# A change to a kernel

A Trainium2 kernel in raw Bass. Each change is traced through the code before it is run; then its result is given, and at the end why.

## The inputs

From the reference program:

~~~python
kernel_name = 'mk_xattn_ffn_d1_seqx_r8_ed7b4d'
~~~

The reference program's inputs, by name, type and shape:

~~~text
x: float32 [2, 512, 128]
ctx_1024: float32 [2, 32, 128]
L0_xattn_Wq: float32 [128, 128]
L0_xattn_bq: float32 [128]
L0_xattn_Wk: float32 [128, 128]
L0_xattn_bk: float32 [128]
L0_xattn_Wv: float32 [128, 128]
L0_xattn_bv: float32 [128]
L0_xattn_Wo: float32 [128, 128]
L0_xattn_bo: float32 [128]
L0_ffn_gate_weight: float32 [32, 128]
L0_ffn_e_score_correction_bias: float32 [32]
L0_ffn_experts_gate_up: float32 [32, 128, 128]
L0_ffn_experts_down: float32 [32, 128, 64]
L0_ffn_shared_gate_w: float32 [128, 128]
L0_ffn_shared_up_w: float32 [128, 128]
L0_ffn_shared_down_w: float32 [128, 128]
~~~

## The kernel

This version passes the check below. Parts that the changes do not touch are left out, as marked.

~~~python
from contextlib import ExitStack
import concourse.bass as bass
from concourse import mybir
F32 = mybir.dt.float32
F32R = mybir.dt.float32r
BF16 = mybir.dt.bfloat16
ALU = mybir.AluOpType
ACT = mybir.ActivationFunctionType
AXIS_X = mybir.AxisListType.X
P = 128
B = 2
SEQ = 512
TPB = SEQ // P
T = B * SEQ
HEADS, HD, KEYS = 16, 8, 32
HPG = P // KEYS
HG = HEADS // HPG
VE_W = HPG * HD + HPG
EXPERTS, GROUPS, TOP_GROUPS, TOP_K = 32, 8, 4, 6
EPG = EXPERTS // GROUPS
ROUTE_SCALE = 2.5
INTER = 64
PAIRS = EXPERTS // 2
W_GU, W_D = 2 * P, P
W_PAIR = W_GU + W_D
UNITS = B * (PAIRS + 1)
K = 3
LAG = 3
STEADY = 11
NEAR = (8, 6)
FAR = tuple(PAIRS - n for n in NEAR)
RING = NEAR[0] + 1
H_BUFS = 3
DVE_HIGH = (1, 2, 3, 4, 5)
RAW_DOWN = (UNITS - B, UNITS - 1)
def weighted_at(n):
    first, last = PAIRS + 1, PAIRS + NEAR[1] + 1
    if first <= n <= last:
        return tuple(m for m in (n - 1, n) if m >= first and (m < n or n == last))
    return (n,) if n < UNITS - 1 else ()
WARM = 9
SLOTS = 18
PARTS = 2
W_CUTS = [0, 3, 6, 11, PAIRS + 1]
EPS = 1e-5
SENTINEL = -3.0e38
TAKEN = 3.0e38
SMALL = [("ctx4T", B * P), ("wk", P), ("wq", P), ("bq", 1), ("bk", 1),
         ("wv", P), ("wo", P), ("bv", P), ("bo", P), ("gate", EXPERTS), ("ebias", EXPERTS)]
def columns(names):
    at, where = 0, {}
    for name, n in names:
        where[name] = (at, at + n)
        at += n
    return where, at
SMALL_AT, SMALL_W = columns(SMALL)
SMALL_CUTS = [0, SMALL_AT["wv"][0], SMALL_W]
def xattn_moe(nc, x_tok, small_in, weights_in, route_rows, out_t):
    ctx = ExitStack()
    with ctx:
        def sb(name, shape, dt=F32):
            return ctx.enter_context(nc.sbuf_tensor(name, shape, dt))
        def sem(name):
            return ctx.enter_context(nc.semaphore(name))
        routes = sb("routes", [P, SLOTS * SEQ])
        x, xn, xb, att, y = (routes[:, n * T:(n + 1) * T] for n in range(5))
        probs = routes[:, 5 * T:(5 + HG) * T].rearrange("p (b g s) -> p b g s", b=B, g=HG)
        small = sb("small", [P, SMALL_W])
        raw_w = sb("raw_w", [P, (PAIRS + 1) * W_PAIR])
        def part(name):
            return small[:, SMALL_AT[name][0]:SMALL_AT[name][1]]
        eps_col = sb("eps_col", [P, 1])
        act_scratch = sb("act_scratch", [P, 1])
        warm = sb("warm", [P, SEQ], BF16)
        ident = sb("ident", [P, P])
        head_of_row = sb("head_of_row", [P, HEADS])
        local_head = sb("local_head", [P, HPG, HD])
        neg_pick = sb("neg_pick", [P, HG, P])
        neg_pick_r = sb("neg_pick_r", [P, HG, P], F32R)
        pick = xn[0:PARTS * EXPERTS, 0:NEAR[0] * P]
        pick_r = sb("pick_r", [PARTS * EXPERTS, NEAR[0] * P], F32R)
        k_hi = sb("k_hi", [P, B * KEYS], F32R)
        k_lo = sb("k_lo", [P, B * KEYS])
        kblk_hi = sb("kblk_hi", [P, B, HEADS, KEYS], F32R)
        kblk_lo = sb("kblk_lo", [P, B, HEADS, KEYS], F32R)
        v_rep = sb("v_rep", [P, B, P])
        v_ext = sb("v_ext", [P, B, HG, VE_W])
        wq_hi = sb("wq_hi", [P, P], F32R)
        wq_lo = sb("wq_lo", [P, P], F32R)
        stats = sb("stats", [P, B * TPB, 6])
        mv = sb("mv", [P, B * TPB, 2])
        std = sb("std", [P, B * TPB])
        rstd = sb("rstd", [P, B * TPB])
        xn_hi = sb("xn_hi", [P, T], F32R)
        xn_lo = sb("xn_lo", [P, T], F32R)
        q_hi = sb("q_hi", [P, T], F32R)
        q_lo = sb("q_lo", [P, T], F32R)
        smax = sb("smax", [P, B * TPB, P])
        smax_t = sb("smax_t", [P, T], F32R)
        rden = sb("rden", [P, B * TPB, HG, HPG])
        att_t = sb("att_t", [P, T])
        stats2 = sb("stats2", [P, B * TPB, 6])
        mv2 = sb("mv2", [P, B * TPB, 2])
        rstd2 = sb("rstd2", [P, B * TPB])
        minus_half = sb("minus_half", [P, TPB])
        var_eps = sb("var_eps", [P, B * TPB])
        yn = sb("yn", [P, T])
        yn_hi = sb("yn_hi", [P, T], F32R)
        yn_lo = sb("yn_lo", [P, T], F32R)
        gate_hi = sb("gate_hi", [P, EXPERTS], F32R)
        gate_lo = sb("gate_lo", [P, EXPERTS], F32R)
        score_t = sb("score_t", [EXPERTS, T])
        sfc = sb("sfc", [P, B, TPB, EXPERTS])
        g_pad = GROUPS + TOP_GROUPS
        e_pad = EXPERTS + 8 - TOP_K
        g_max = sb("g_max", [P, B, TPB, g_pad])
        g_top = sb("g_top", [P, B, TPB, 8])
        g_mark = sb("g_mark", [P, B, TPB, g_pad])
        masked = sb("masked", [P, B, TPB, e_pad])
        e_top = sb("e_top", [P, B, TPB, 8])
        e_mark = sb("e_mark", [P, B, TPB, e_pad])
        chosen = sb("chosen", [P, B, TPB, EXPERTS])
        ch_sum = sb("ch_sum", [P, B, TPB])
        comb = sb("comb", [P, B, TPB, EXPERTS])
        comb_t = sb("comb_t", [PARTS * EXPERTS, SEQ], F32R)
        comb_rows = sb("comb_rows", [EXPERTS, T])
        w_hi = [sb(f"w_hi{p}", [P, W_PAIR], F32R) for p in range(PAIRS + 1)]
        w_lo = [sb(f"w_lo{p}", [P, W_PAIR], F32R) for p in range(PAIRS + 1)]
        nmr = sb("nmr", [P, B * TPB])
        nmr2 = sb("nmr2", [P, B * TPB])
        act_g = [sb(f"act_g{j}", [P, SEQ]) for j in range(2)]
        h = [sb(f"h{j}", [P, SEQ]) for j in range(H_BUFS)]
        h_hi = [q_hi[:, j * SEQ:(j + 1) * SEQ] for j in range(2)]
        h_lo = [q_lo[:, j * SEQ:(j + 1) * SEQ] for j in range(2)]
        result = att_t
        def high_weight_at(pair):
            if pair in DVE_HIGH:
                return w_hi_dve_ready, DVE_HIGH.index(pair) + 1
            return w_hi_ready, pair + 1 - len([p for p in DVE_HIGH if p < pair])
        def ring_at(n):
            return W_PAIR + n % RING * SEQ
        def gu(n):
            return raw_w[:, ring_at(n):ring_at(n) + SEQ]
        def split_under(n):
            return (ring_at(n) + SEQ - 1) // W_PAIR + 1
        bank = [ctx.enter_context(nc.psum_tensor(f"bank{i}", [P, SEQ], F32)) for i in range(8)]
        k_ps, v_ps = bank[6], bank[5]
        xn_bank = [bank[0], bank[3]]
        q_bank = [bank[2], bank[1]]
        smax_bank = [bank[0], bank[1]]
        shift_bank = [[bank[4], bank[5], bank[2], bank[3]], [bank[5], bank[2], bank[3], bank[6]]]
        sum_bank = [[bank[0], bank[4]], [bank[1], bank[5]]]
        att_bank = [[bank[0], bank[4]], [bank[1], bank[1]]]
        proj_bank = [[bank[0], bank[4]], [bank[1], bank[1]]]
        yn_bank = [[bank[0], bank[4]], [bank[1], bank[1]]]
        router_bank = [bank[7], bank[7]]
        acc = [bank[0], bank[1]]
        gate_bank = [bank[2], bank[4]]
        up_bank = [bank[6], bank[3]]
        spread_bank = bank[5]
        def per_batch(name):
            return [sem(f"{name}_b{b}") for b in range(B)]
        x_in = per_batch("x_in")
        small_in_s = [sem(f"small_in{n}") for n in range(2)]
        w_in = [sem(f"w_in{n}") for n in range(len(W_CUTS) - 1)]
        rows_out = per_batch("rows_out")
        routes_in = [[sem(f"routes_in_b{b}_{i}") for i in range(FAR[b])] for b in range(B)]
        out_done = sem("out_done")
        eps_set = sem("eps_set")
        warm_set = sem("warm_set")
        ident_set = sem("ident_set")
        heads_set = sem("heads_set")
        neg_pick_set = sem("neg_pick_set")
        smax_set = sem("smax_set")
        pads_set = sem("pads_set")
        pick_set = sem("pick_set")
        xb_ready = per_batch("xb_ready")
        pool_step = sem("pool_step")
        kblk_hi_ready = per_batch("kblk_hi_ready")
        kblk_lo_ready = per_batch("kblk_lo_ready")
        vext_ready = per_batch("vext_ready")
        rstd2_ready = per_batch("rstd2_ready")
        w_lo_ready = sem("w_lo_ready")
        gu_pool_ready = sem("gu_pool_ready")
        h_lo_ready = sem("h_lo_ready")
        table = sem("table")
        std_ready = per_batch("std_ready")
        k_hi_ready = sem("k_hi_ready")
        xn_act_ready = per_batch("xn_act_ready")
        xn_hi_ready = per_batch("xn_hi_ready")
        q_hi_ready = per_batch("q_hi_ready")
        smax_t_ready = per_batch("smax_t_ready")
        probs_ready = per_batch("probs_ready")
        w_hi_ready = sem("w_hi_ready")
        w_hi_dve_ready = sem("w_hi_dve_ready")
        att_t_ready = per_batch("att_t_ready")
        yn_ready = per_batch("yn_ready")
        yn_hi_ready = per_batch("yn_hi_ready")
        sigmoid_ready = per_batch("sigmoid_ready")
        comb_hi_ready = sem("comb_hi_ready")
        comb_rows_ready = per_batch("comb_rows_ready")
        silu_ready = sem("silu_ready")
        up_read = sem("up_read")
        h_hi_ready = sem("h_hi_ready")
        result_ready = [sem(f"result_ready{n}") for n in range(3)]
        vec_step = sem("vec_step")
        var_ready = per_batch("var_ready")
        nmr_ready = per_batch("nmr_ready")
        xn_dve_ready = sem("xn_dve_ready")
        kv_read = sem("kv_read")
        small_hi_ready = sem("small_hi_ready")
        xn_lo_ready = per_batch("xn_lo_ready")
        q_lo_ready = per_batch("q_lo_ready")
        smax_ready = per_batch("smax_ready")
        att_ready = per_batch("att_ready")
        y_ready = per_batch("y_ready")
        var2_ready = per_batch("var2_ready")
        nmr2_ready = per_batch("nmr2_ready")
        yn_lo_ready = per_batch("yn_lo_ready")
        comb_ready = per_batch("comb_ready")
        comb_lo_ready = sem("comb_lo_ready")
        gu_ready = sem("gu_ready")
        h_ready = sem("h_ready")
        last_gu_ready = sem("last_gu_ready")
        kv_done = sem("kv_done")
        xn_t_done = per_batch("xn_t_done")
        q_done = per_batch("q_done")
        score_done = per_batch("score_done")
        smax_t_done = per_batch("smax_t_done")
        score_t_done = per_batch("score_t_done")
        av_done = [[sem(f"av_done_b{b}_{half}") for half in range(2)] for b in range(B)]
        att_t_done = per_batch("att_t_done")
        proj_done = per_batch("proj_done")
        yn_t_done = per_batch("yn_t_done")
        logits_done = per_batch("logits_done")
        score_back = per_batch("score_back")
        comb_rows_done = per_batch("comb_rows_done")
        gate_done = sem("gate_done")
        up_done = sem("up_done")
        spread_done = sem("spread_done")
        down_done = sem("down_done")
        def unit(n):
            return (0, n) if n <= PAIRS else (1, (n - PAIRS) % (PAIRS + 1))
        def routed(n):
            return unit(n)[1] > 0
        def ahead(n):
            return 0 < n <= K
        def spread_out(n):
            b, pair = unit(n)
            return 0 < pair <= NEAR[b]
        def gated_at(n):
            return (gu_pool_ready, n) if ahead(n) else (gu_ready, 1 if n == 0 else n - K + 1)
        def product_of(n):
            return h[n % H_BUFS][:] if routed(n) else gu(n)
        def tile_of(tensor, b, t, w=P):
            i = b * TPB + t
            return tensor[:, i * w:(i + 1) * w]
        def row(tensor, b):
            return tensor[:, b * SEQ:(b + 1) * SEQ]
        def stretch(tensor, b, lo, hi):
            return tensor[:, b * SEQ + lo * P:b * SEQ + hi * P]
        def slot(s):
            return routes[:, s * SEQ:(s + 1) * SEQ]
        SLOTS_OF = [list(range(10, 10 + FAR[0])), [1, 3, 5, 7, 9, 6, 8, 0, 2, 4] + list(range(10, FAR[1]))]
        def keys_of(keys, b):
            return keys[:, b * KEYS:(b + 1) * KEYS].bitcast(F32).unsqueeze(1).broadcast_to([P, HEADS, KEYS])
        def router_scores(b):
            return router_bank[b][:, SEQ // 2:SEQ // 2 + TPB * EXPERTS].rearrange("p (t e) -> p t e", t=TPB)
        def group_marks(b):
            return router_bank[b][:, 0:TPB * GROUPS].rearrange("p (t g) -> p t g", t=TPB)
        def chosen_scale(b):
            return router_bank[b][:, TPB * GROUPS:TPB * GROUPS + TPB]
        def chosen_inverse(b):
            return router_bank[b][:, TPB * GROUPS + TPB:TPB * GROUPS + 2 * TPB]
        def head_mask():
            return head_of_row[:].unsqueeze(2).broadcast_to([P, HEADS, KEYS])
        block = ctx.enter_context(nc.Block())
        @block.sync
        def _(sp):
            for n in range(2):
                sp.dma_start(row(x, n), x_tok[:, n * SEQ:(n + 1) * SEQ]).then_inc(x_in[n], 16)
                lo, hi = SMALL_CUTS[n:n + 2]
                sp.dma_start(small[:, lo:hi], small_in[:, lo:hi]).then_inc(small_in_s[n], 16)
# ... lines 284 to 286 left out
            def rows(b):
                sp.wait_ge(comb_rows_ready[b], 1)
                sp.dma_start(row(route_rows, b), row(comb_rows, b)).then_inc(rows_out[b], 16)
                sp.wait_ge(rows_out[b], 16)
            def routes_of(b, i):
                pair = NEAR[b] + 1 + i
                for j in range(2):
                    expert = 2 * (pair - 1) + j
                    sp.dma_start(slot(SLOTS_OF[b][i])[j * INTER:(j + 1) * INTER, :],
                                 route_rows[expert:expert + 1, b * SEQ:(b + 1) * SEQ].broadcast_to([INTER, SEQ])
                                 ).then_inc(routes_in[b][i], 16)
            rows(0)
# ... lines 299 to 301 left out
            for i, s in enumerate(SLOTS_OF[1]):
                if s in SLOTS_OF[0]:
                    sp.wait_ge(h_ready, NEAR[0] + 1 + SLOTS_OF[0].index(s))
                routes_of(1, i)
            sp.wait_ge(result_ready[0], 1)
# ... lines 307 to 309 left out
            sp.wait_ge(out_done, 16 * 3)
        @block.gpsimd
        def _(pool):
            steps = [0]
            def step(ins):
                steps[0] += 1
                ins.then_inc(pool_step, 1)
                pool.wait_ge(pool_step, steps[0])
            nc.gpsimd.memset(eps_col[:], EPS).then_inc(eps_set, 1)
            nc.gpsimd.memset(warm[:], 0.0).then_inc(warm_set, 1)
            step(nc.gpsimd.memset(ident[:], 0.0))
            nc.gpsimd.affine_select(out=ident[:], in_=ident[:], compare_op=ALU.not_equal, fill=1.0, base=0,
                                    pattern=[[-1, P]], channel_multiplier=1).then_inc(ident_set, 1)
            step(nc.gpsimd.memset(head_of_row[:], 1.0))
            step(nc.gpsimd.affine_select(out=head_of_row[:], in_=head_of_row[:], compare_op=ALU.is_ge, fill=0.0,
                                         base=0, pattern=[[-HD, HEADS]], channel_multiplier=1))
            nc.gpsimd.affine_select(out=head_of_row[:], in_=head_of_row[:], compare_op=ALU.is_ge, fill=0.0,
                                    base=HD - 1, pattern=[[HD, HEADS]], channel_multiplier=-1).then_inc(heads_set, 1)
            step(nc.gpsimd.memset(local_head[:], 1.0))
            step(nc.gpsimd.affine_select(out=local_head[:], in_=local_head[:], compare_op=ALU.is_ge, fill=0.0,
                                         base=0, pattern=[[-KEYS, HPG], [0, HD]], channel_multiplier=1))
            step(nc.gpsimd.affine_select(out=local_head[:], in_=local_head[:], compare_op=ALU.is_ge, fill=0.0,
                                         base=KEYS - 1, pattern=[[KEYS, HPG], [0, HD]], channel_multiplier=-1))
            step(nc.gpsimd.memset(neg_pick[:], -1.0))
            nc.gpsimd.affine_select(out=neg_pick_r[:].rearrange("p g (h k) -> p g h k", h=HPG),
                                    in_=neg_pick[:].rearrange("p g (h k) -> p g h k", h=HPG),
                                    compare_op=ALU.is_equal, fill=0.0, base=0,
                                    pattern=[[-HPG, HG], [-1, HPG], [0, KEYS]],
                                    channel_multiplier=1).then_inc(neg_pick_set, 1)
            step(nc.gpsimd.memset(minus_half[:], -0.5))
            nc.gpsimd.memset(smax[:], 0.0).then_inc(smax_set, 1)
            def keys_high(b):
                nc.gpsimd.tensor_tensor(kblk_hi[:, b], keys_of(k_hi, b), head_mask(),
                                        ALU.mult).then_inc(kblk_hi_ready[b], 1)
            def keys_low(b):
                pool.wait_ge(kv_read, 1)
                nc.gpsimd.tensor_tensor(kblk_lo[:, b], keys_of(k_lo, b), head_mask(),
                                        ALU.mult).then_inc(kblk_lo_ready[b], 1)
            def values(b):
                pool.wait_ge(kv_read, 2)
                mask = local_head[:].rearrange("p h d -> p (h d)").unsqueeze(1).broadcast_to([P, HG, HPG * HD])
                nc.gpsimd.tensor_tensor(v_ext[:, b, :, 0:HPG * HD],
                                        v_rep[:, b].rearrange("p (g c) -> p g c", g=HG), mask,
                                        ALU.mult).then_inc(vext_ready[b], 1)
                nc.gpsimd.tensor_copy(v_ext[:, b, :, HPG * HD:VE_W],
                                      local_head[:, :, 0].unsqueeze(1).broadcast_to([P, HG, HPG])
                                      ).then_inc(vext_ready[b], 1)
            def with_bias(b):
                pool.wait_ge(small_in_s[1], 16)
                pool.wait_ge(x_in[b], 16)
                nc.gpsimd.tensor_tensor(row(xb, b).rearrange("p (t f) -> p t f", t=TPB),
                                        row(x, b).rearrange("p (t f) -> p t f", t=TPB),
                                        part("bo").unsqueeze(1).broadcast_to([P, TPB, P]),
                                        ALU.add).then_inc(xb_ready[b], 1)
            def low_weights(pair):
                pool.wait_ge(*high_weight_at(pair))
                nc.gpsimd.tensor_tensor(w_lo[pair][:], raw_w[:, pair * W_PAIR:(pair + 1) * W_PAIR],
                                        w_hi[pair][:].bitcast(F32), ALU.subtract).then_inc(w_lo_ready, 1)
            def deviation(b, lo, hi, count):
                v = slice(b * TPB + lo, b * TPB + hi)
                pool.wait_ge(var2_ready[b], count)
                nc.gpsimd.tensor_tensor(rstd2[:, v], var_eps[:, v], minus_half[:, lo:hi],
                                        ALU.pow).then_inc(rstd2_ready[b], 1)
            def gated(n):
                pool.wait_ge(silu_ready, n + 1)
                pool.wait_ge(up_read, n)
                nc.gpsimd.tensor_tensor(gu(n), gu(n), act_g[n % 2][:], ALU.mult).then_inc(gu_pool_ready, 1)
            def low_part(n):
                pool.wait_ge(h_hi_ready, n + 1)
                nc.gpsimd.tensor_tensor(h_lo[n % 2], product_of(n), h_hi[n % 2].bitcast(F32),
                                        ALU.subtract).then_inc(h_lo_ready, 1)
            pool.wait_ge(heads_set, 1)
            pool.wait_ge(k_hi_ready, 1)
            pool.wait_ge(xn_dve_ready, 2)
            keys_high(0)
            keys_low(0)
            values(0)
            keys_high(1)
            keys_low(1)
            with_bias(0)
            values(1)
            with_bias(1)
            nc.gpsimd.memset(g_max[:], SENTINEL).then_inc(pads_set, 1)
            nc.gpsimd.memset(masked[:], SENTINEL).then_inc(pads_set, 1)
            for pair in range(10):
                low_weights(pair)
            deviation(0, 0, 2, 1)
            deviation(0, 2, 4, 2)
            for pair in range(10, 13):
                low_weights(pair)
            pool.wait_ge(xn_t_done[1], 1)
            step(nc.gpsimd.memset(pick, 0.0))
            step(nc.gpsimd.affine_select(out=pick, in_=pick, compare_op=ALU.not_equal, fill=1.0, base=0,
                                         pattern=[[-2, NEAR[0]], [-1, 2], [0, INTER]], channel_multiplier=1))
            nc.gpsimd.affine_select(out=pick_r[:], in_=pick, compare_op=ALU.not_equal, fill=1.0, base=-EXPERTS,
                                    pattern=[[-2, NEAR[0]], [-1, 2], [0, INTER]],
                                    channel_multiplier=1).then_inc(pick_set, 1)
            low_part(0)
            gated(1)
            low_weights(13)
            gated(2)
            low_weights(14)
            gated(3)
            low_part(1)
            low_part(2)
            low_weights(15)
            deviation(1, 0, 4, 1)
            for n in range(3, UNITS):
                if n == 6:
                    low_weights(16)
                if n not in RAW_DOWN:
                    low_part(n)
        @block.scalar
        def _(act):
            tables = [0]
            def load_table(func):
                if tables[0]:
                    act.wait_ge(table, tables[0])
                tables[0] += 1
                nc.scalar.activation(act_scratch[:], eps_col[:], func).then_inc(table, 1)
            def deviation(b):
                v = slice(b * TPB, (b + 1) * TPB)
                act.wait_ge(var_ready[b], 1)
                nc.scalar.activation(std[:, v], mv[:, v, 1], ACT.Sqrt, bias=eps_col[:]).then_inc(std_ready[b], 1)
            def normalise(b, tiles):
                act.wait_ge(nmr_ready[b], 1)
                for t in tiles:
                    i = b * TPB + t
                    nc.scalar.activation(tile_of(xn, b, t), tile_of(x, b, t), ACT.Identity, bias=nmr[:, i:i + 1],
                                         scale=rstd[:, i:i + 1]).then_inc(xn_act_ready[b], 1)
            def normalise_again(b, tiles, count):
                act.wait_ge(nmr2_ready[b], count)
                for t in tiles:
                    i = b * TPB + t
                    nc.scalar.activation(tile_of(yn, b, t), tile_of(y, b, t), ACT.Identity, bias=nmr2[:, i:i + 1],
                                         scale=rstd2[:, i:i + 1]).then_inc(yn_ready[b], 1)
            def evacuate(dst, src, wait, n, ready):
                act.wait_ge(wait, n)
                nc.scalar.activation(dst, src, ACT.Copy).then_inc(ready, 1)
            def query(b):
                act.wait_ge(q_done[b], 1)
                nc.scalar.activation(row(q_hi, b), q_bank[b][:], ACT.Identity,
                                     bias=part("bq")).then_inc(q_hi_ready[b], 1)
            def exps(b, g):
                act.wait_ge(score_t_done[b], g + 1)
                nc.scalar.activation(probs[:, b, g], shift_bank[b][g][:], ACT.Exp,
                                     scale=HD ** -0.5).then_inc(probs_ready[b], 1)
            def sigmoid(b):
                act.wait_ge(logits_done[b], 1)
                nc.scalar.activation(row(score_t, b), router_bank[b][0:EXPERTS, :],
                                     ACT.Sigmoid).then_inc(sigmoid_ready[b], 1)
            def high_weights(*pairs):
                for pair in pairs:
                    if pair in W_CUTS or pair == DVE_HIGH[-1] + 1:
                        act.wait_ge(w_in[[lo <= pair for lo in W_CUTS].index(False) - 1], 16)
                    at = pair * W_PAIR
                    nc.scalar.activation(w_hi[pair][:], raw_w[:, at:at + W_PAIR],
                                         ACT.Copy).then_inc(w_hi_ready, 1)
            def silu(n):
                act.wait_ge(gate_done, n + 1)
                if n >= 2:
                    act.wait_ge(*gated_at(n - 2))
                nc.scalar.activation(act_g[n % 2][:], gate_bank[n % 2][:], ACT.Silu).then_inc(silu_ready, 1)
            def up_out(n):
                act.wait_ge(up_done, n + 1)
                act.wait_ge(w_lo_ready, split_under(n))
                nc.scalar.activation(gu(n), up_bank[n % 2][:], ACT.Copy).then_inc(up_read, 1)
            def high_part(n):
                if routed(n):
                    act.wait_ge(h_ready, n)
                else:
                    act.wait_ge(*gated_at(n))
                if n >= 2:
                    act.wait_ge(down_done, n - 1)
                nc.scalar.activation(h_hi[n % 2], product_of(n), ACT.Copy).then_inc(h_hi_ready, 1)
            def route_high(b):
                if b:
                    act.wait_ge(spread_done, NEAR[0])
                evacuate(comb_t[0:EXPERTS, :], router_bank[b][0:EXPERTS, :], comb_rows_done[b], 1, comb_hi_ready)
            def rows(b):
                act.wait_ge(comb_lo_ready, b + 1)
                evacuate(row(comb_rows, b), router_bank[b][0:EXPERTS, :], comb_rows_done[b], 1, comb_rows_ready[b])
            act.wait_ge(eps_set, 1)
            load_table(ACT.Sqrt)
            act.wait_ge(kv_done, 1)
            nc.scalar.activation(k_hi[:], k_ps[:, 0:B * KEYS], ACT.Identity, bias=part("bk")).then_inc(k_hi_ready, 1)
            deviation(0)
            normalise(0, (2, 3))
            evacuate(row(xn_hi, 0), xn_bank[0][:], xn_t_done[0], 1, xn_hi_ready[0])
            deviation(1)
            query(0)
            normalise(1, range(TPB))
            load_table(ACT.Exp)
            evacuate(row(xn_hi, 1), xn_bank[1][:], xn_t_done[1], 1, xn_hi_ready[1])
            high_weights(0)
            evacuate(row(smax_t, 0), smax_bank[0][:], smax_t_done[0], 1, smax_t_ready[0])
            for g in range(HG):
                exps(0, g)
            query(1)
            high_weights(6, 7, 8)
            evacuate(stretch(att_t, 0, 0, 2), att_bank[0][0][:, 0:2 * P], att_t_done[0], 1, att_t_ready[0])
            high_weights(9)
            evacuate(stretch(att_t, 0, 2, 4), att_bank[0][1][:, 2 * P:4 * P], att_t_done[0], 2, att_t_ready[0])
            evacuate(row(smax_t, 1), smax_bank[1][:], smax_t_done[1], 1, smax_t_ready[1])
            high_weights(10)
            for g in range(HG):
                exps(1, g)
            evacuate(stretch(yn_hi, 0, 0, 2), yn_bank[0][0][:, 0:2 * P], yn_t_done[0], 1, yn_hi_ready[0])
            normalise_again(0, (2, 3), 1)
            evacuate(stretch(yn_hi, 0, 2, 4), yn_bank[0][1][:, 2 * P:4 * P], yn_t_done[0], 2, yn_hi_ready[0])
            load_table(ACT.Sigmoid)
            high_weights(11)
            sigmoid(0)
            load_table(ACT.Silu)
            high_weights(12)
            silu(0)
            silu(1)
            high_part(0)
            up_out(1)
            high_weights(13)
            silu(2)
            up_out(2)
            high_weights(14)
            silu(3)
            up_out(3)
            silu(4)
            route_high(0)
            silu(5)
            evacuate(row(att_t, 1), att_bank[1][0][:], att_t_done[1], 1, att_t_ready[1])
            rows(0)
            silu(6)
            high_part(1)
            high_weights(15)
            high_part(2)
            silu(7)
            high_part(3)
            silu(8)
            high_part(4)
            high_weights(16)
            high_part(5)
            normalise_again(1, range(TPB), 1)
            silu(9)
            high_part(6)
            evacuate(row(yn_hi, 1), yn_bank[1][0][:], yn_t_done[1], 1, yn_hi_ready[1])
            high_part(7)
            silu(10)
            high_part(8)
            load_table(ACT.Sigmoid)
            sigmoid(1)
            load_table(ACT.Silu)
            high_part(9)
            for n in range(STEADY, UNITS):
                if n == 18:
                    route_high(1)
                    rows(1)
# ... lines 565 to 568 left out
                if n == PAIRS + LAG + 1:
                    act.wait_ge(down_done, PAIRS + 1)
                    nc.scalar.activation(row(result, 0), acc[0][:], ACT.Copy).then_inc(result_ready[0], 1)
            act.wait_ge(down_done, UNITS + 1)
            for half in range(2):
                nc.scalar.activation(stretch(result, 1, 2 * half, 2 * half + 2),
                                     acc[1][:, 2 * half * P:2 * (half + 1) * P],
                                     ACT.Copy).then_inc(result_ready[1 + half], 1)
            act.wait_ge(result_ready[2], 1)
            act.dma_start(stretch(out_t, 1, 2, 4), stretch(result, 1, 2, 4)).then_inc(out_done, 16)
        @block.vector
        def _(dve):
            steps = [0]
            def mark(ins):
                steps[0] += 1
                ins.then_inc(vec_step, 1)
            def settle():
                dve.wait_ge(vec_step, steps[0])
            def step(ins):
                mark(ins)
                settle()
            def moments(src, st, out, b, lo=0, hi=TPB):
                for t in range(lo, hi):
                    mark(nc.vector.bn_stats(st[:, b * TPB + t], tile_of(src, b, t)))
                settle()
                for t in range(lo, hi):
                    last = nc.vector.bn_aggr(out[:, b * TPB + t], st[:, b * TPB + t])
                return last
            def reciprocal_deviation(b):
                v = slice(b * TPB, (b + 1) * TPB)
                dve.wait_ge(std_ready[b], 1)
                step(nc.vector.reciprocal(rstd[:, v], std[:, v]))
                nc.vector.scalar_tensor_tensor(nmr[:, v], mv[:, v, 0], -1.0, rstd[:, v], ALU.mult,
                                               ALU.mult).then_inc(nmr_ready[b], 1)
            def normalise(b, tiles):
                for t in tiles:
                    i = b * TPB + t
                    nc.vector.tensor_scalar(tile_of(xn, b, t), tile_of(x, b, t), mv[:, i, 0:1], rstd[:, i:i + 1],
                                            ALU.subtract, ALU.mult).then_inc(xn_dve_ready, 1)
            def low_of(lo, hi, src, hi_ready, count, ready):
                dve.wait_ge(hi_ready, count)
                nc.vector.tensor_tensor(lo, src, hi.bitcast(F32), ALU.subtract).then_inc(ready, 1)
            def query_low(b):
                dve.wait_ge(q_hi_ready[b], 1)
                nc.vector.scalar_tensor_tensor(row(q_lo, b), q_bank[b][:], part("bq"), row(q_hi, b).bitcast(F32),
                                               ALU.add, ALU.subtract).then_inc(q_lo_ready[b], 1)
            def high_weights(*pairs):
                for pair in pairs:
                    if pair in W_CUTS or pair == DVE_HIGH[0]:
                        dve.wait_ge(w_in[[lo <= pair for lo in W_CUTS].index(False) - 1], 16)
                    at = pair * W_PAIR
                    nc.vector.tensor_copy(w_hi[pair][:], raw_w[:, at:at + W_PAIR]).then_inc(w_hi_dve_ready, 1)
            def score_max(b, t):
                dve.wait_ge(score_done[b], t + 1)
                if b == 0 and t == 0:
                    dve.wait_ge(smax_set, 1)
                nc.vector.tensor_reduce(out=smax[:, b * TPB + t, 0:HEADS],
                                        in_=bank[6 + t % 2][:].rearrange("p (h k) -> p h k", k=KEYS),
                                        op=ALU.max, axis=AXIS_X).then_inc(smax_ready[b], 1)
            def attended(b, half):
                where = sum_bank[b][half]
                i = b * TPB + 2 * half
                dve.wait_ge(av_done[b][half], 1)
                sums = where[:, 0:2 * HG * VE_W].rearrange("p (g c) -> p g c", c=VE_W)
                dens = rden[:, i:i + 2].rearrange("p t g h -> p (t g) h")
                step(nc.vector.reciprocal(dens, sums[:, :, HPG * HD:VE_W]))
                nc.vector.tensor_tensor(
                    att[:, i * P:(i + 2) * P].rearrange("p (g h d) -> p g h d", h=HPG, d=HD),
                    sums[:, :, 0:HPG * HD].rearrange("p g (h d) -> p g h d", d=HD),
                    dens.unsqueeze(3).broadcast_to([P, 2 * HG, HPG, HD]), ALU.mult).then_inc(att_ready[b], 1)
            def residual(b, lo, hi, count):
                dve.wait_ge(proj_done[b], count)
                dve.wait_ge(xb_ready[b], 1)
                nc.vector.tensor_tensor(stretch(y, b, lo, hi), proj_bank[b][lo // 2][:, lo * P:hi * P],
                                        stretch(xb, b, lo, hi), ALU.add).then_inc(y_ready[b], 1)
                dve.wait_ge(y_ready[b], count)
                mark(moments(y, stats2, mv2, b, lo, hi))
                settle()
                v = slice(b * TPB + lo, b * TPB + hi)
                nc.vector.tensor_scalar(var_eps[:, v], mv2[:, v, 1], EPS, 0.0, ALU.add,
                                        ALU.add).then_inc(var2_ready[b], 1)
            def shift_again(b, lo, hi, count):
                v = slice(b * TPB + lo, b * TPB + hi)
                dve.wait_ge(rstd2_ready[b], count)
                nc.vector.scalar_tensor_tensor(nmr2[:, v], mv2[:, v, 0], -1.0, rstd2[:, v], ALU.mult,
                                               ALU.mult).then_inc(nmr2_ready[b], 1)
            def normalise_again(b, tiles, count):
                dve.wait_ge(rstd2_ready[b], count)
                for t in tiles:
                    i = b * TPB + t
                    nc.vector.tensor_scalar(tile_of(yn, b, t), tile_of(y, b, t), mv2[:, i, 0:1], rstd2[:, i:i + 1],
                                            ALU.subtract, ALU.mult).then_inc(yn_ready[b], 1)
            def route_groups(b):
                dve.wait_ge(score_back[b], 1)
                step(nc.vector.tensor_tensor(sfc[:, b], router_scores(b),
                                             part("ebias").unsqueeze(1).broadcast_to([P, TPB, EXPERTS]), ALU.add))
                step(nc.vector.tensor_reduce(out=g_max[:, b, :, 0:GROUPS],
                                             in_=sfc[:, b].rearrange("p t (g e) -> p t g e", e=EPG),
                                             op=ALU.max, axis=AXIS_X))
                for t in range(TPB):
                    mark(nc.vector.max(g_top[:, b, t], g_max[:, b, t, 0:GROUPS]))
                settle()
                mark(nc.vector.memset(g_top[:, b, :, TOP_GROUPS:8], SENTINEL))
            def mark_groups(b):
                settle()
                for t in range(TPB):
                    mark(nc.vector.match_replace(out=g_mark[:, b, t], in_to_replace=g_top[:, b, t],
                                                 in_values=g_max[:, b, t], imm_value=TAKEN))
                settle()
                step(nc.vector.tensor_scalar(group_marks(b), g_mark[:, b, :, 0:GROUPS], TAKEN, None, ALU.is_equal))
                mark(nc.vector.tensor_tensor(
                    masked[:, b, :, 0:EXPERTS].rearrange("p t (g e) -> p t g e", e=EPG),
                    sfc[:, b].rearrange("p t (g e) -> p t g e", e=EPG),
                    group_marks(b).unsqueeze(3).broadcast_to([P, TPB, GROUPS, EPG]), ALU.mult))
            def route_experts(b):
                settle()
                for t in range(TPB):
                    mark(nc.vector.max(e_top[:, b, t], masked[:, b, t, 0:EXPERTS]))
                settle()
                step(nc.vector.memset(e_top[:, b, :, TOP_K:8], SENTINEL))
                for t in range(TPB):
                    mark(nc.vector.match_replace(out=e_mark[:, b, t], in_to_replace=e_top[:, b, t],
                                                 in_values=masked[:, b, t], imm_value=TAKEN))
            def route_weights(b):
                settle()
                step(nc.vector.scalar_tensor_tensor(chosen[:, b], e_mark[:, b, :, 0:EXPERTS], TAKEN, router_scores(b),
                                                    ALU.is_equal, ALU.mult))
                step(nc.vector.tensor_reduce(out=ch_sum[:, b], in_=chosen[:, b], op=ALU.add, axis=AXIS_X))
                step(nc.vector.tensor_scalar(chosen_scale(b), ch_sum[:, b], 1e-20, 1.0 / ROUTE_SCALE, ALU.add, ALU.mult))
                step(nc.vector.reciprocal(chosen_inverse(b), chosen_scale(b)))
                nc.vector.tensor_tensor(comb[:, b], chosen[:, b],
                                        chosen_inverse(b).unsqueeze(2).broadcast_to([P, TPB, EXPERTS]),
                                        ALU.mult).then_inc(comb_ready[b], 1)
            def route_low(b):
                dve.wait_ge(comb_hi_ready, b + 1)
                nc.vector.tensor_tensor(comb_t[EXPERTS:2 * EXPERTS, :], router_bank[b][0:EXPERTS, :],
                                        comb_t[0:EXPERTS, :].bitcast(F32), ALU.subtract).then_inc(comb_lo_ready, 1)
            def gated(n):
                dve.wait_ge(silu_ready, n + 1)
                dve.wait_ge(up_done, n + 1)
                out = gu(n) if n == 0 or spread_out(n) else up_bank[n % 2][:]
                if n < RING:
                    dve.wait_ge(w_lo_ready, split_under(n))
                elif spread_out(n):
                    dve.wait_ge(h_ready, n - RING)
                nc.vector.tensor_tensor(out, up_bank[n % 2][:], act_g[n % 2][:], ALU.mult).then_inc(gu_ready, 1)
            def weighted(n):
# ... lines 716 to 719 left out
                if spread_out(n):
                    dve.wait_ge(spread_done, b * NEAR[0] + pair)
                    route = spread_bank[:]
                else:
                    i = pair - NEAR[b] - 1
                    dve.wait_ge(routes_in[b][i], 2 * 16)
                    route = slot(SLOTS_OF[b][i])
                product = gu(n) if spread_out(n) else up_bank[n % 2][:]
                nc.vector.tensor_tensor(h[n % H_BUFS][:], product, route, ALU.mult).then_inc(h_ready, 1)
            dve.wait_ge(x_in[0], 16)
# ... lines 730 to 820 left out
        def _(pe):
            def high(out, lhs_t, rhs, start=True):
                nc.tensor.matmul(out, lhs_t[0], rhs[0], start=start, stop=False)
                nc.tensor.matmul(out, lhs_t[1], rhs[0], start=False, stop=False)
            def low(out, lhs_t, rhs, stop=True):
                return nc.tensor.matmul(out, lhs_t[0], rhs[1], start=False, stop=stop)
            def turn(where, src, b, lo, hi):
                for t in range(lo, hi):
                    last = nc.tensor.transpose(where[:, t * P:(t + 1) * P], tile_of(src, b, t), ident[:])
                return last
            def query_high(b):
                pe.wait_ge(small_hi_ready, 1)
                pe.wait_ge(xn_hi_ready[b], 1)
                high(q_bank[b][:], (wq_hi[:], wq_lo[:]), (row(xn_hi, b), row(xn_lo, b)))
            def query_low(b):
                pe.wait_ge(xn_lo_ready[b], 1)
                low(q_bank[b][:], (wq_hi[:], wq_lo[:]), (row(xn_hi, b), row(xn_lo, b))).then_inc(q_done[b], 1)
            def scores(b, t):
                if t == 0:
                    pe.wait_ge(q_hi_ready[b], 1)
                    pe.wait_ge(kblk_hi_ready[b], 1)
                    if b == 0:
                        pe.wait_ge(kv_read, 1)
                if t >= 2:
                    pe.wait_ge(smax_ready[b], t - 1)
                elif b:
                    pe.wait_ge(smax_ready[0], 3 + t)
                nc.tensor.matmul(bank[6 + t % 2][:], tile_of(q_hi, b, t), kblk_hi[:, b].rearrange("p h k -> p (h k)"),
                                 start=True, stop=True).then_inc(score_done[b], 1)
            def turn_max(b, t):
                if t == 0:
                    pe.wait_ge(*((xn_lo_ready[0], 1) if b == 0 else (q_lo_ready[1], 1)))
                pe.wait_ge(smax_ready[b], t + 1)
                last = nc.tensor.transpose(smax_bank[b][:, t * P:(t + 1) * P], smax[:, b * TPB + t], ident[:])
                if t == TPB - 1:
                    last.then_inc(smax_t_done[b], 1)
            def keys_for(b, g):
                hs = slice(g * HPG, (g + 1) * HPG)
                return (kblk_hi[:, b, hs].rearrange("p h k -> p (h k)"), kblk_lo[:, b, hs].rearrange("p h k -> p (h k)"))
            def shifted_high(b, g):
# ... lines 861 to 869 left out
                elif g < 3:
                    pe.wait_ge(probs_ready[0], 2 + g)
                else:
                    pe.wait_ge(smax_ready[1], 3)
                high(shift_bank[b][g][:], keys_for(b, g), (row(q_hi, b), row(q_lo, b)))
            def shifted_low(b, g):
                if g == 0:
                    pe.wait_ge(q_lo_ready[b], 1)
                low(shift_bank[b][g][:], keys_for(b, g), (row(q_hi, b), row(q_lo, b)), stop=False)
            def shift(b, g):
                if g == 0:
                    pe.wait_ge(neg_pick_set, 1)
                    pe.wait_ge(smax_t_ready[b], 1)
                nc.tensor.matmul(shift_bank[b][g][:], neg_pick_r[:, g], row(smax_t, b),
                                 start=False, stop=True).then_inc(score_t_done[b], 1)
# ... lines 885 to 897 left out
            def turn_att(b, lo, hi):
                pe.wait_ge(att_ready[b], hi // 2)
                turn(att_bank[b][lo // 2], att, b, lo, hi).then_inc(att_t_done[b], 1)
            def project(b, lo, hi, count):
                pe.wait_ge(att_t_ready[b], count)
                for t in range(lo, hi):
                    last = nc.tensor.matmul(proj_bank[b][lo // 2][:, t * P:(t + 1) * P], tile_of(att_t, b, t), part("wo"),
                                            start=True, stop=True)
                last.then_inc(proj_done[b], 1)
            def turn_yn(b, lo, hi):
                pe.wait_ge(yn_ready[b], hi)
                turn(yn_bank[b][lo // 2], yn, b, lo, hi).then_inc(yn_t_done[b], 1)
            def logits(b):
                pe.wait_ge(small_hi_ready, 2)
                pe.wait_ge(yn_hi_ready[b], 2 - b)
                if b == 0:
                    pe.wait_ge(smax_ready[1], TPB)
                else:
                    pe.wait_ge(comb_rows_ready[0], 1)
                    pe.wait_ge(comb_lo_ready, 1)
                out, lhs_t, rhs = router_bank[b][0:EXPERTS, :], (gate_hi[:], gate_lo[:]), (row(yn_hi, b), row(yn_lo, b))
                high(out, lhs_t, rhs)
                pe.wait_ge(yn_lo_ready[b], 2 - b)
                low(out, lhs_t, rhs).then_inc(logits_done[b], 1)
            def turn_scores(b):
                pe.wait_ge(sigmoid_ready[b], 1)
                for t in range(TPB):
                    last = nc.tensor.transpose(router_scores(b)[:, t], tile_of(score_t, b, t), ident[0:EXPERTS, 0:EXPERTS])
                last.then_inc(score_back[b], 1)
            def turn_rows(b):
                pe.wait_ge(comb_ready[b], 1)
                for t in range(TPB):
                    last = nc.tensor.transpose(router_bank[b][0:EXPERTS, t * P:(t + 1) * P], comb[:, b, t], ident[:])
                last.then_inc(comb_rows_done[b], 1)
            def inject(b):
                pe.wait_ge(y_ready[b], 2 - b)
                pe.wait_ge(yn_lo_ready[b], 2 - b)
                for t in range(TPB):
                    nc.tensor.matmul(acc[b][:, t * P:(t + 1) * P], tile_of(y, b, t), ident[:],
                                     is_transpose=True, start=t == 0, stop=False)
            def weights_of(pair, cols):
                return (w_hi[pair][:, cols], w_lo[pair][:, cols])
            def gate(n):
                b, pair = unit(n)
                if n == 0:
                    pe.wait_ge(yn_hi_ready[0], 2)
                    pe.wait_ge(probs_ready[1], 2)
                elif n == 1:
                    pe.wait_ge(yn_lo_ready[0], 2)
                else:
                    pe.wait_ge(silu_ready, n - 1)
                if n == PAIRS + 1:
                    pe.wait_ge(yn_lo_ready[1], 1)
                if b == 0:
                    pe.wait_ge(w_lo_ready, pair + 1)
                operands = weights_of(pair, slice(0, P)), (row(yn_hi, b), row(yn_lo, b))
                high(gate_bank[n % 2][:], *operands)
                if n == 0:
                    pe.wait_ge(yn_lo_ready[0], 2)
                low(gate_bank[n % 2][:], *operands).then_inc(gate_done, 1)
            def up(n):
                b, pair = unit(n)
                if n == 0:
                    pe.wait_ge(probs_ready[1], 4)
                elif n == 1:
                    pe.wait_ge(probs_ready[1], 3)
                elif ahead(n - 2):
                    pe.wait_ge(up_read, n - 2)
                elif n == 2 or spread_out(n - 2):
                    pe.wait_ge(*gated_at(n - 2))
                else:
                    pe.wait_ge(h_ready, n - 2)
                operands = weights_of(pair, slice(P, 2 * P)), (row(yn_hi, b), row(yn_lo, b))
                high(up_bank[n % 2][:], *operands)
                low(up_bank[n % 2][:], *operands).then_inc(up_done, 1)
            def gate_up(n):
                gate(n)
                up(n)
            def spread(n):
                b, pair = unit(n)
                if n == 1:
                    pe.wait_ge(pick_set, 1)
                    pe.wait_ge(att_ready[1], 2)
                else:
                    pe.wait_ge(h_ready, n - 1 if pair > 1 else NEAR[0])
                if pair == 1:
                    pe.wait_ge(comb_lo_ready, b + 1)
                nc.tensor.matmul(spread_bank[:], pick_r[:, (pair - 1) * P:pair * P], comb_t[:],
                                 start=True, stop=True).then_inc(spread_done, 1)
            def down(n):
                b, pair = unit(n)
                if n in RAW_DOWN:
                    pe.wait_ge(h_ready, n)
                    nc.tensor.matmul(acc[b][:], raw_w[:, pair * W_PAIR + W_GU:(pair + 1) * W_PAIR], h[n % H_BUFS][:],
                                     start=False, stop=False).then_inc(down_done, 1)
                    return
                operands = weights_of(pair, slice(W_GU, W_PAIR)), (h_hi[n % 2], h_lo[n % 2])
                pe.wait_ge(h_hi_ready, n + 1)
                high(acc[b][:], *operands, start=False)
                pe.wait_ge(h_lo_ready, n + 1)
                low(acc[b][:], *operands, stop=n == PAIRS).then_inc(down_done, 1)
            def keep_warm(where, n):
                for _ in range(n):
                    nc.tensor.matmul(where[:], warm[:, 0:P], warm[:], start=True, stop=True)
            pe.wait_ge(warm_set, 1)
            keep_warm(bank[7], WARM)
            pe.wait_ge(small_in_s[0], 16)
            ctx_t = part("ctx4T").rearrange("p (b r k) -> p b r k", b=B, r=HPG)
            nc.tensor.matmul(k_ps[:, 0:B * KEYS], part("wk"), ctx_t[:, :, 0, :],
                             start=True, stop=True).then_inc(kv_done, 1)
            pe.wait_ge(ident_set, 1)
            pe.wait_ge(xn_dve_ready, 2)
            turn(xn_bank[0], xn, 0, 0, 2)
            pe.wait_ge(xn_act_ready[0], 2)
            turn(xn_bank[0], xn, 0, 2, 4).then_inc(xn_t_done[0], 1)
            pe.wait_ge(small_in_s[1], 16)
            for b in range(B):
                last = nc.tensor.matmul(v_ps[:, b * P:(b + 1) * P], part("ctx4T")[:, b * P:(b + 1) * P],
                                        part("wv"), start=True, stop=True)
            last.then_inc(kv_done, 1)
            query_high(0)
            keep_warm(bank[4], 1)
            query_low(0)
            keep_warm(bank[4], 3)
            scores(0, 0)
            scores(0, 1)
            shifted_high(0, 0)
            scores(0, 2)
            shifted_high(0, 1)
            scores(0, 3)
            pe.wait_ge(xn_act_ready[1], TPB)
            turn(xn_bank[1], xn, 1, 0, 4).then_inc(xn_t_done[1], 1)
            for t in range(TPB):
                turn_max(0, t)
            query_high(1)
            shifted_low(0, 0)
            shifted_low(0, 1)
            shift(0, 0)
            shift(0, 1)
            shifted_high(0, 2)
            shifted_low(0, 2)
            shift(0, 2)
            query_low(1)
            head_sums(0, 0, 0)
            shifted_high(0, 3)
            shifted_low(0, 3)
            shift(0, 3)
            head_sums(0, 0, 1)
            head_sums(0, 0, 2)
            scores(1, 0)
            scores(1, 1)
            head_sums(0, 0, 3)
            head_sums(0, 1, 0)
            scores(1, 2)
            head_sums(0, 1, 1)
            head_sums(0, 1, 2)
            scores(1, 3)
            head_sums(0, 1, 3)
            turn_att(0, 0, 2)
# ... lines 1057 to 1142 left out
def kernel(**inputs):
# ... lines 1144 to 1169 left out
    aps = [nc.dram_tensor(f"{k}_dram", v.shape, _mybir.dt.from_np(v.dtype), kind="ExternalInput").ap()
           for k, v in arrays.items()]
    out_t = nc.dram_tensor("out_t_dram", (P, T), _mybir.dt.float32, kind="ExternalOutput").ap()
    route_rows = nc.dram_tensor("route_rows_dram", (EXPERTS, T), _mybir.dt.float32, kind="Internal").ap()
    xattn_moe(nc, *aps, route_rows, out_t)
    r = _run(nc, [{f"{k}_dram": v for k, v in arrays.items()}], core_ids=[0])
    return r.results[0]["out_t_dram"].T.reshape(B, SEQ, P)
~~~

## The check

Each version is built for the chip and then run in the instruction-level simulator with its race detector on. The run must end, and the outputs must be finite and agree with the reference within bounds. A version can fail by a data race, a semaphore race, a deadlock, NaN or inf, wrong values, a read of memory that it has not written, or a refusal by the build. The simulator fills memory that was never written with NaN and refuses most reads of bytes that still belong to an earlier tile.

## Change 1, to the kernel above

~~~diff
--- before.py
+++ after.py
@@ -27,7 +27,7 @@
 K = 3
 LAG = 3
 STEADY = 11
-NEAR = (8, 6)
+NEAR = (8, 4)
 FAR = tuple(PAIRS - n for n in NEAR)
 RING = NEAR[0] + 1
 H_BUFS = 3
@@ -77,8 +77,8 @@
         local_head = sb("local_head", [P, HPG, HD])
         neg_pick = sb("neg_pick", [P, HG, P])
         neg_pick_r = sb("neg_pick_r", [P, HG, P], F32R)
-        pick = xn[0:PARTS * EXPERTS, 0:NEAR[0] * P]
-        pick_r = sb("pick_r", [PARTS * EXPERTS, NEAR[0] * P], F32R)
+        pick = xn[:, 0:NEAR[0] * P]
+        pick_r = sb("pick_r", [P, NEAR[0] * P], F32R)
         k_hi = sb("k_hi", [P, B * KEYS], F32R)
         k_lo = sb("k_lo", [P, B * KEYS])
         kblk_hi = sb("kblk_hi", [P, B, HEADS, KEYS], F32R)
@@ -122,7 +122,7 @@
         chosen = sb("chosen", [P, B, TPB, EXPERTS])
         ch_sum = sb("ch_sum", [P, B, TPB])
         comb = sb("comb", [P, B, TPB, EXPERTS])
-        comb_t = sb("comb_t", [PARTS * EXPERTS, SEQ], F32R)
+        comb_t = sb("comb_t", [P, SEQ], F32R)
         comb_rows = sb("comb_rows", [EXPERTS, T])
         w_hi = [sb(f"w_hi{p}", [P, W_PAIR], F32R) for p in range(PAIRS + 1)]
         w_lo = [sb(f"w_lo{p}", [P, W_PAIR], F32R) for p in range(PAIRS + 1)]
@@ -172,6 +172,7 @@
         heads_set = sem("heads_set")
         neg_pick_set = sem("neg_pick_set")
         smax_set = sem("smax_set")
+        comb_pad_set = sem("comb_pad_set")
         pads_set = sem("pads_set")
         pick_set = sem("pick_set")
         xb_ready = per_batch("xb_ready")
@@ -397,6 +398,7 @@
             deviation(0, 2, 4, 2)
             for pair in range(10, 13):
                 low_weights(pair)
+            nc.gpsimd.tensor_copy(comb_t[:], warm[:]).then_inc(comb_pad_set, 1)
             pool.wait_ge(xn_t_done[1], 1)
             step(nc.gpsimd.memset(pick, 0.0))
             step(nc.gpsimd.affine_select(out=pick, in_=pick, compare_op=ALU.not_equal, fill=1.0, base=0,
@@ -485,6 +487,8 @@
             def route_high(b):
                 if b:
                     act.wait_ge(spread_done, NEAR[0])
+                else:
+                    act.wait_ge(comb_pad_set, 1)
                 evacuate(comb_t[0:EXPERTS, :], router_bank[b][0:EXPERTS, :], comb_rows_done[b], 1, comb_hi_ready)
             def rows(b):
                 act.wait_ge(comb_lo_ready, b + 1)
~~~

### Trace

1. The hunks, in order.
- `NEAR = (8, 4)`: FAR goes from (8, 10) to (8, 12). `SLOTS_OF[1]`, `routes_in[1]`, `weighted_at`, `spread_out` and every near/far branch move for units 21 and 22.
- `pick` and `pick_r` cover 128 partitions instead of 64; columns stay 0:1024.
- `comb_t` becomes [128, 512] F32R.
- New semaphore `comb_pad_set`.
- Pool gains a `tensor_copy` of `warm` into `comb_t`, before the `xn_t_done[1]` wait.
- ACT `route_high(0)` waits for `comb_pad_set` at 1.

2. Space and shapes. An SBUF tensor with fewer partitions still reserves its bytes on all of them, so `pick_r` (4096 B) and `comb_t` (2048 B) do not grow. The semaphores grow by three, to roughly 150. In `spread`, both operands now have 128 contraction rows, with output [128, 512] in one bank, which is a legal matmul.

3. Do rows 64..127 contribute anything? The first select fills 1 where p - 2i - j = 0, i in 0..7, so p is 0..15. The second has base -32 and fills p 32..47. Rows 64..127 of `pick_r` keep the memset's 0. `comb_t` rows 64..127 receive bf16 0.0 from `warm`, converted to F32R by the writer. The products are 0 times 0, with no NaN, and the sum is unchanged.

4. Is `warm` complete before the Pool copy reads it? Its memset only increments `warm_set`, and Pool never waits on that. The chain is: PE `wait_ge(warm_set, 1)`, then the wk matmul raises `kv_done`; ACT waits for it before raising `k_hi_ready`; Pool has `wait_ge(k_hi_ready, 1)` before `keys_high(0)`. That orders all Q7 cores' writes ahead of the copy. The other accesses to `warm` are PE reads.

5. Who else writes `comb_t`? ACT writes 0:32 after `wait_ge(comb_pad_set, 1)`. DVE writes 32:64 after `comb_hi_ready`, which follows that ACT write. PE `spread(1)` waits for `comb_lo_ready` 1, so it inherits the pad's completion too. For batch 1, ACT waits for `spread_done` 8 before overwriting, and rows 64..127 stay zero.

6. Can the new wait block ACT? ACT issues `silu(3)` before `route_high(0)`, and it waits for `gu_pool_ready` 1. Pool's `gated(1)` comes after the copy in Pool's order. The pad is therefore issued with no dependence on `route_high`, so no cycle forms.

7. The wider `pick` overwrites xn partitions 64..127. xn's readers are the PE transposes; `xn_t_done[1]` is on the last of them and matmuls complete in order, so batch 0's are covered. The route DMAs into slots 2 and 3 follow `rows(0)` on SP, hence `comb_rows_ready[0]`, hence ACT's earlier `silu(3)`, hence Pool's `gated(1)` behind both selects. Each core has finished its selects by then.

8. Slots of batch 1: ten entries plus `range(10, 12)` gives 12, matching FAR[1]. The last two, slots 10 and 11, were batch 0's for units 9 and 10. SP waits for `h_ready` at 8+1+0 = 9 and 10. One increment per routed unit makes those exactly `weighted(9)` and `weighted(10)`, each of which had itself waited for its DMAs. Slot reuse is ordered. The highest expert is 31.

9. `weighted_at`: first 17, last 21. n=17 gives (), n=18 gives (17,), n=20 gives (19,), n=21 gives (20, 21), n=22 gives (22,), n=32 gives (32,), n=33 gives (). Every unit appears once. Unit 21 is pair 5, i=0, slot 1; unit 32 is pair 16, i=11, slot 11.

10. Banks: `gated(21)` writes `up_bank[1]` in place and `weighted(21)` reads it before `gated(22)`. PE `up(23)` waits for `h_ready` 21, since unit 21 is no longer near. `up(22)` waits for `gated_at(20)`, count 18; unit 20 went to the ring, so its bank is free. Ring slots for 17..20 are 8, 0, 1, 2, guarded by `h_ready` 8..11. `spread(17)` waits for `h_ready` 8, and `spread(18)` for 17; `weighted(17)` waits for `spread_done` 9. The counts match.

11. Could earlier far routes deadlock? `weighted(21)` needs ACT's `rows(1)` at n == 18, which needs `comb_lo_ready` 2, already required by `spread(17)`. `up(23)` lies later on PE, so no printed edge points backwards. The start of `weighted`, the SP waits at 299 to 301 and the PE and DVE steady loops are left out; whether they hold a fixed near count is not visible.

12. The forecast is a pass. The riskiest new access is the Pool copy over all of `comb_t`, closed by `act.wait_ge(comb_pad_set, 1)`. Second comes slot 10's reuse, closed by the `h_ready` wait of 9. The remaining doubt is the unseen loop schedule.

Verdict before the run: it passes the check (chance of passing: 87 in 100).

### Result

The version passed the check.

## Why change 1 passed

A near version failed with a data race:

~~~text
RaceCondition: Serialization hazard (Pool instruction with Q7 core 4 reading SBUF partitions 64-79 then Pool instruction with Q7 core 0 reading SBUF partitions 64-79): the earlier instruction is Pool instruction #46 and engine Pool is only synchronized with Pool instructions through #43 when the current instruction issues; two Q7 cores both reading, or both writing, the same 16 SBUF partitions at the same time can corrupt data and hang the Pool engine (seen on trn2 hardware). Make the Pool engine wait for the earlier instruction's completion before it issues the current one.
Earlier instruction:
[cut]
~~~

From that version to this one:

~~~diff
--- before.py
+++ after.py
@@ -399,5 +399,5 @@
             for pair in range(10, 13):
                 low_weights(pair)
-            nc.gpsimd.tensor_copy(comb_t[PARTS * EXPERTS:, :], warm[PARTS * EXPERTS:, :]).then_inc(comb_pad_set, 1)
+            nc.gpsimd.tensor_copy(comb_t[:], warm[:]).then_inc(comb_pad_set, 1)
             pool.wait_ge(xn_t_done[1], 1)
             step(nc.gpsimd.memset(pick, 0.0))
@@ -488,4 +488,6 @@
                 if b:
                     act.wait_ge(spread_done, NEAR[0])
+                else:
+                    act.wait_ge(comb_pad_set, 1)
                 evacuate(comb_t[0:EXPERTS, :], router_bank[b][0:EXPERTS, :], comb_rows_done[b], 1, comb_hi_ready)
             def rows(b):
@@ -980,5 +982,4 @@
                 if n == 1:
                     pe.wait_ge(pick_set, 1)
-                    pe.wait_ge(comb_pad_set, 1)
                     pe.wait_ge(att_ready[1], 2)
                 else:
~~~

The weak place is the added Pool copy, because no semaphore wait separates it from the Pool instructions before it. The near version copied `comb_t[PARTS * EXPERTS:, :]` from `warm[PARTS * EXPERTS:, :]`, which start at partition 64. The settled rule, shown in the message, counts Q7 cores from the operand's start, so core 0 reads 64-79 there. The earlier instruction in the message has core 4 reading 64-79, which is the map of an operand starting at 0. That is likely the last `low_weights` subtraction. The skill's GPSIMD page says consecutive Pool instructions are no barrier between cores.

The passing line `nc.gpsimd.tensor_copy(comb_t[:], warm[:])` starts at 0 on both operands. The neighbouring `low_weights` and `memset(pick, 0.0)` also start at 0, so each core keeps its own 16 partitions and its program order.

The wider copy now also writes rows 0 to 63. ACT's write of `comb_t[0:EXPERTS, :]` is held by `act.wait_ge(comb_pad_set, 1)`; DVE's write follows through `comb_hi_ready`, and `spread(1)` through `comb_lo_ready`. A full-range copy without the ACT wait was not run.

Rows 64 to 127 are zero in both `pick_r` and `comb_t`, so they add nothing to the `spread` sums.

On a chip. No chip run of this version is shown, and a pass in the simulator leaves that open.

The trace in hindsight. The forecast was right. Steps 5 and 6 decided the ordering: the pad finishes before ACT's write, and the new wait closes no cycle. No step compared the start partition of the added copy with that of its Pool neighbours; step 12 closes the copy by the ACT wait alone.

Step 9 is false in "Every unit appears once": unit 33 appears never, since n=33 gives (); units 0 to 32 appear once each. The other recounted numbers hold.

Steps 10 and 11 rest partly on left-out DVE and PE loops, above all "reads it before `gated(22)`". The pass settles, for the simulator, the doubt about a fixed near count in those loops.

To carry over. When a Pool instruction is added on part of the partitions, compare its operands' start partition with those of the unwaited Pool instructions around it; a different start gives the same 16 partitions to another core. When the range is widened to align the starts, recheck who else writes the added rows.
